# A change to a kernel

A Trainium2 kernel in Tile for eight cores. Each change is traced through the code before it is run; then its result is given, and at the end why.

## The inputs

From the reference program:

~~~python
kernel_name = 'mk_adj_resnorm_d1_adj_1024_871dae'
_drawn_inputs = setup_float32
def setup_float32(seed: int = 0):
    np.random.seed(seed)
    _w = jnp.asarray
    def _rec_inputs():
        import jax
        import jax.numpy as jnp
        _gk = jax.random.key(0)
        x = -0.0002928 + 1 * jax.random.normal(jax.random.fold_in(_gk, 1), (4096, 1024), jnp.float32)
        _a = jax.random.bernoulli(jax.random.fold_in(_gk, 2), 0.00195312, (4096, 4096))
        _af = _a.astype(jnp.float32)
        adj = _af
        return x, adj
    x, adj = _rec_inputs()
    def _L0_gnn_setup():
        import jax, jax.numpy as jnp
        import numpy as np
        N = 4096
        D_IN = 1024
        H = 16
        DH = D_IN // H
        ALPHA = 0.2
        MASK_VAL = -65500.0
        key = jax.random.key(0)
        ks = jax.random.split(key, 7)
        x = jax.random.normal(ks[0], (N, D_IN), dtype=jnp.float32)
        adj = jax.random.randint(ks[1], (N, N), 0, 2).astype(jnp.float32)
        s = 1.0 / np.sqrt(D_IN)
        W_seq = jax.random.normal(ks[2], (D_IN, D_IN), dtype=jnp.float32) * s
        a1 = jax.random.normal(ks[3], (DH,), dtype=jnp.float32) / np.sqrt(DH)
        a2 = jax.random.normal(ks[4], (DH,), dtype=jnp.float32) / np.sqrt(DH)
        W_out = jax.random.normal(ks[5], (D_IN, D_IN), dtype=jnp.float32) * s
        b_out = jax.random.normal(ks[6], (D_IN,), dtype=jnp.float32) * 0.01
        return {'x': x, 'adj': adj, 'W_seq': W_seq, 'a1': a1, 'a2': a2, 'W_out': W_out, 'b_out': b_out}
    _L0_gnn_all = _L0_gnn_setup()
    _L0_gnn_in = {k: v for k, v in _L0_gnn_all.items() if k in ('W_seq', 'a1', 'a2', 'W_out', 'b_out', )}
    del _L0_gnn_all
    return {
        "x": x,
        "adj": adj,
        "L0_gnn_W_seq": _L0_gnn_in["W_seq"],
        "L0_gnn_a1": _L0_gnn_in["a1"],
        "L0_gnn_a2": _L0_gnn_in["a2"],
        "L0_gnn_W_out": _L0_gnn_in["W_out"],
        "L0_gnn_b_out": _L0_gnn_in["b_out"],
    }
def setup_float32(seed=0):
    import zlib
    import numpy as np
    out = dict(_drawn_inputs(seed))
    spreads = {}
    factors = {'L0_gnn_b_out': 6.668}
    for name, (base, spread) in spreads.items():
        noise = np.random.default_rng([zlib.crc32(name.encode()), seed]).standard_normal(out[name].shape)
        drawn = base * np.exp(spread * noise) if base else spread * noise
        out[name] = jnp.asarray(drawn.astype(out[name].dtype))
    for name, factor in factors.items():
        out[name] = (out[name] * factor).astype(out[name].dtype)
    return out
def setup_inputs():
    return {k: jnp.asarray(v).astype(jnp.bfloat16) for k, v in setup_float32(0).items()}
~~~

## The kernel

This version passes the check below.

~~~python
from collections import deque
import concourse.bass as bass
from concourse import mybir
from concourse.masks import make_identity
from concourse.replica_groups import get_cc_xor_peer_info
ALU = mybir.AluOpType
ACTF = mybir.ActivationFunctionType
AX = mybir.AxisListType
BF = mybir.dt.bfloat16
F32 = mybir.dt.float32
F16 = mybir.dt.float16
U32 = mybir.dt.uint32
U16 = mybir.dt.uint16
N, D, H, DH = 4096, 1024, 16, 64
RT = 4
ET = 9
K = 32
F = D + 2 * H
ALPHA = 0.2
GROUPS = [list(range(8))]
def input_shard_spec():
    r = ("core_a", "core_b", "hbm")
    return {"x": (r, None), "adj": (r, None)}
def _rank0_route(arm):
    rank = arm.logical % 8
    peer = get_cc_xor_peer_info(arm.logical, rank, node_id_4=arm.node_id_4)
    route = dict(pid=peer.peer_pid, routing_id=peer.peer_routing_id, dma_engine_mask=peer.peer_dma_mask)
    return rank, route
def _arrivals_at_rank0():
    return [bin(get_cc_xor_peer_info(r, r, node_id_4=0).peer_dma_mask).count("1") for r in range(1, 8)]
def kernel(tc, ins, outs):
    nc = tc.nc
    x, adj = ins["x"], ins["adj"]
    w_seq, w_out = ins["L0_gnn_W_seq"], ins["L0_gnn_W_out"]
    a1, a2, b_out = ins["L0_gnn_a1"], ins["L0_gnn_a2"], ins["L0_gnn_b_out"]
    out = outs[0]
    table = nc.dram_tensor("seq_table", [8, 512, F], U16)
    table_rows = table[:, :, :].flatten().rearrange("(a b) -> a b", b=F)
    lands = [nc.dram_tensor(f"land{t}", [8, 128, D], BF) for t in range(RT)]
    on0 = nc.sync.partition_id() == 0
    ET_ = mybir.EngineType
    ordered = {ET_.PE, ET_.Activation, ET_.DVE, ET_.Pool}
    with (
        tc.sbuf_pool(name="const", bufs=1) as cp,
        tc.sbuf_pool(name="work", bufs=1) as wp,
        tc.psum_pool(name="big", bufs=3) as pb,
        tc.psum_pool(name="small", bufs=2) as ps,
        tc.manual_schedule(engines=ordered),
    ):
        nc.scalar.preload_act_table_set("natural_log_exp_and_others")
        xt = [cp.tile([128, D], BF, name=f"x{t}") for t in range(RT)]
        wseq = wp.tile([128, 8, D], BF, name="wseq", tag="b16", bufs=2)
        WT = wp.tile([128, 8, 8, 128], BF, name="WT", tag="b16", bufs=2)
        ad = [wp.tile([128, N], BF, name=f"ad{t}", tag="b8", bufs=10) for t in range(RT)]
        wv = w_seq[:, :].rearrange("(k p) n -> p k n", p=128)
        def load_x(t):
            nc.sync.dma_start(out=xt[t][:], in_=x[t * 128:(t + 1) * 128, :])
        def load_adj(t):
            nc.sync.dma_start(out=ad[t][:], in_=adj[t * 128:(t + 1) * 128, :])
        acol = cp.tile([128, 2], BF, name="acol")
        load_adj(0)
        load_x(0)
        for q in range(4):
            nc.sync.dma_start(out=wseq[:, 2 * q:2 * q + 2, :], in_=wv[:, 2 * q:2 * q + 2, :])
            if q == 0:
                for i, av in enumerate((a1, a2)):
                    for hh in range(2):
                        nc.sync.dma_start(out=acol[hh * DH:(hh + 1) * DH, i:i + 1], in_=av[:].unsqueeze(1))
        for t in range(1, RT):
            load_x(t)
        for t in range(1, RT):
            load_adj(t)
        bo = cp.tile([2, D], BF, name="bo")
        nc.vector.memset(bo[:], 1.0)
        nc.scalar.dma_start(out=bo[0:1, :], in_=b_out[:].unsqueeze(0))
        ident = cp.tile([128, 128], BF, name="ident")
        make_identity(nc, ident[:])
        ablk = cp.tile([128, 2, 2], BF, name="ablk")
        nc.vector.memset(ablk[:], 0.0)
        seg_iota = cp.tile([128, 256], BF, name="seg_iota")
        nc.gpsimd.iota(seg_iota[:], [[1, 256]], base=1, channel_multiplier=0, allow_small_or_imprecise_dtypes=True)
        seg_base = cp.tile([128, 16, 8], F32, name="seg_base")
        nc.gpsimd.iota(seg_base[:], [[256, 16], [0, 8]], base=0, channel_multiplier=0, allow_small_or_imprecise_dtypes=True)
        upper = cp.tile([128, 128], BF, name="upper")
        nc.gpsimd.memset(upper[:], 1.0)
        nc.gpsimd.affine_select(out=upper[:], in_=upper[:], compare_op=ALU.is_gt, fill=0.0, base=0, pattern=[[1, 128]], channel_multiplier=-1)
        iota_e = cp.tile([128, ET * 128], F16, name="iota_e")
        nc.gpsimd.iota(iota_e[:], [[1, ET * 128]], base=0, channel_multiplier=0, allow_small_or_imprecise_dtypes=True)
        iota_k = cp.tile([128, K], F32, name="iota_k")
        nc.gpsimd.iota(iota_k[:], [[1, K]], base=0, channel_multiplier=0, allow_small_or_imprecise_dtypes=True)
        epos = cp.tile([128, ET], F32, name="epos")
        nc.gpsimd.iota(epos[:], [[128, ET]], base=0, channel_multiplier=1, allow_small_or_imprecise_dtypes=True)
        ones_r = cp.tile([2, 128], BF, name="ones_r")
        nc.vector.memset(ones_r[:], 1.0)
        ones32 = cp.tile([32, 128], F32, name="ones32")
        nc.vector.memset(ones32[:], 1.0)
        identf = cp.tile([128, 128], F32, name="identf")
        nc.vector.tensor_copy(identf[:], ident[:])
        V = cp.tile([128, RT, K + 1 + H], F32, name="V")
        mine = cp.tile([128, RT, F], U16, name="mine")
        s2v = mine[:, :, D:F].bitcast(F32)
        s2own = cp.tile([128, RT, H], F32, name="s2own")
        s2all = cp.tile([128, 8, RT, H], F32, name="s2all")
        wa = cp.tile([128, 8, 2, 8, 2], BF, name="wa")
        wout = wp.tile([128, 8, D], BF, name="wout", tag="b16", bufs=2)
        xT = [None] * RT
        def x_transpose(t):
            pt = ps.tile([128, 8, 128], BF, name="sm")
            for k in range(8):
                nc.tensor.transpose(pt[:, k, :], xt[t][:, k * 128:(k + 1) * 128], ident[:])
            xT[t] = wp.tile([128, 8, 128], BF, name=f"xT{t}")
            nc.scalar.copy(xT[t][:], pt[:])
        def fold_scores(fill):
            pwa = ps.tile([128, 8, 8, 2, 2], F32, name="sm")
            for g in range(4):
                pt = pb.tile([128, 2, 8, 128], BF, name="mm")
                for kk in range(2):
                    for c in range(8):
                        nc.tensor.transpose(pt[:, kk, c, :], wseq[:, 2 * g + kk, c * 128:(c + 1) * 128], ident[:])
                nc.scalar.copy(WT[:, 2 * g, :, :], pt[:, 0, :, :])
                nc.scalar.copy(WT[:, 2 * g + 1, :, :], pt[:, 1, :, :])
                if g:
                    fold_mm(pwa, g - 1)
            project_seq(0)
            fold_mm(pwa, 3)
            fill(4)
            for q in range(2):
                nc.vector.tensor_copy(wa[:, :, q, :, :], pwa[:, :, :, q, :])
        def fold_mm(pwa, g):
            for k in (2 * g, 2 * g + 1):
                for c in range(8):
                    nc.tensor.matmul(pwa[:, k, c, :, :].rearrange("p a b -> p (a b)"), WT[:, k, c, :], ablk[:].rearrange("p a b -> p (a b)"), start=True, stop=True)
        def project_seq(t):
            sq = pb.tile([128, D], F32, name="mm")
            for k in range(8):
                for hf in range(2):
                    nc.tensor.matmul(sq[:, hf * 512:(hf + 1) * 512], xT[t][:, k, :], wseq[:, k, hf * 512:(hf + 1) * 512], start=(k == 0), stop=(k == 7))
            dst = mine[:, t, 0:D].bitcast(BF)
            nc.scalar.copy(dst.rearrange("p (d h) -> p h d", h=H), sq[:].rearrange("p (h d) -> p h d", h=H))
        def project_scores(t):
            sp = ps.tile([128, 2, H], F32, name="sm")
            for k in range(8):
                nc.tensor.matmul(sp[:].rearrange("p a b -> p (a b)"), xT[t][:, k, :], wa[:, k, :, :, :].rearrange("p q c b -> p (q c b)"), start=(k == 0), stop=(k == 7))
            nc.scalar.copy(s2v[:, t, :], sp[:, 1, :])
            nc.scalar.copy(s2own[:, t, :], sp[:, 1, :])
            nc.scalar.copy(V[:, t, K + 1:], sp[:, 0, :])
        st = [dict() for _ in range(RT)]
        s1e = [cp.tile([128, ET, H], F32, name=f"s1e{t}") for t in range(RT)]
        jidx = [cp.tile([128, ET], U32, name=f"ji{t}") for t in range(RT)]
        onehot = [cp.tile([128, ET, 128], BF, name=f"oh{t}") for t in range(RT)]
        def encode(t, eng, lo=0, hi=16):
            e3 = ad[t][:].rearrange("p (s c) -> p s c", s=16)[:, lo:hi, :]
            eng.tensor_tensor(e3, e3, seg_iota[:].unsqueeze(1).to_broadcast([128, hi - lo, 256]), ALU.mult)
        def segment(t, s):
            if s == 0:
                st[t]["sl"] = wp.tile([128, 16, 8], F32, name="sl", bufs=2)
            nc.vector.max(st[t]["sl"][:, s, :], ad[t][:, s * 256:(s + 1) * 256])
        def slots(t):
            sl = st[t]["sl"]
            mk = wp.tile([128, 16, 8], F32, name="mk", bufs=2)
            deg = wp.tile([128, 1], F32, name="deg", bufs=4)
            degb = wp.tile([128, 1], BF, name="degb", bufs=4)
            half = wp.tile([128, 1], F32, name="half", bufs=4)
            nc.vector.tensor_scalar(mk[:], sl[:], 0.0, None, ALU.is_gt)
            yield 1
            nc.vector.tensor_reduce(deg[:], mk[:].rearrange("p a b -> p (a b)"), AX.X, ALU.add)
            nc.vector.tensor_tensor(mk[:], mk[:], seg_base[:], ALU.mult)
            nc.vector.tensor_copy(degb[:], deg[:])
            nc.vector.tensor_tensor(sl[:], sl[:], mk[:], ALU.add)
            nc.vector.tensor_scalar(half[:], deg[:], 0.5, -0.5, ALU.mult, ALU.add)
            st[t].update(degb=degb, half=half)
            yield 1
            cur = sl[:].rearrange("p a b -> p (a b)")
            for r in range(K // 8):
                nc.vector.max(V[:, t, 8 * r:8 * r + 8], cur)
                yield 1
                if r < K // 8 - 1:
                    nx = wp.tile([128, 128], F32, name="nx", bufs=4)
                    nc.vector.match_replace(nx[:], V[:, t, 8 * r:8 * r + 8], cur, 0.0)
                    cur = nx[:]
                    yield 1
        def ranges(t):
            half = st[t]["half"]
            po = ps.tile([128, 512], F32, name="sm")
            nc.tensor.matmul(po[:, 0:1], upper[:], st[t]["degb"][:], start=True, stop=True)
            yield 1
            nmid = wp.tile([128, 1], F32, name="nmid", bufs=4)
            nc.vector.scalar_tensor_tensor(nmid[:], po[:, 0:1], -1.0, half[:], ALU.mult, ALU.subtract)
            nc.vector.tensor_copy(V[:, t, K:K + 1], po[:, 0:1])
            dist = wp.tile([128, ET * 128], F16, name="dist", bufs=2)
            nc.scalar.activation(dist[:], iota_e[:], ACTF.Abs, bias=nmid[:])
            vh = wp.tile([128, 2, K + 1 + H], BF, name="vh", bufs=2)
            yield 1
            nc.vector.tensor_copy(vh[:, 0, :], V[:, t, :])
            yield 1
            nc.vector.tensor_tensor(vh[:, 1, :], V[:, t, :], vh[:, 0, :], ALU.subtract)
            yield 3
            OT = wp.tile([128, ET, 128], BF, name="OT", bufs=2)
            nc.vector.tensor_scalar(OT[:].rearrange("p a b -> p (a b)"), dist[:], half[:], None, ALU.is_le)
            st[t].update(OT=OT, vh=vh)
        def spread(t):
            OT, vh = st[t]["OT"], st[t]["vh"]
            ev = ps.tile([128, ET, K + 1 + H], F32, name="sm")
            for e in range(ET):
                for q in range(2):
                    nc.tensor.matmul(ev[:, e, :], OT[:, e, :], vh[:, q, :], start=(q == 0), stop=(q == 1))
            pt = pb.tile([128, 2048], BF, name="mm")
            for e in range(ET):
                nc.tensor.transpose(pt[:, e * 128:(e + 1) * 128], OT[:, e, :], ident[:])
            nc.scalar.copy(s1e[t][:], ev[:, :, K + 1:])
            nc.scalar.copy(onehot[t][:].rearrange("p a b -> p (a b)"), pt[:, 0:ET * 128])
            st[t]["ev"] = ev
            yield 5
        def pick(t):
            ev = st[t]["ev"]
            ke = wp.tile([128, ET], F32, name="ke", bufs=2)
            nc.vector.tensor_tensor(ke[:], epos[:], ev[:, :, K], ALU.subtract)
            yield 1
            sel = wp.tile([128, ET, K], F32, name="sel", bufs=2)
            nc.vector.tensor_tensor(sel[:], iota_k[:].unsqueeze(1).to_broadcast([128, ET, K]), ke[:].unsqueeze(2).to_broadcast([128, ET, K]), ALU.is_equal)
            yield 1
            nc.vector.tensor_tensor(sel[:], sel[:], ev[:, :, 0:K], ALU.mult)
            yield 1
            jf = wp.tile([128, ET], F32, name="jf", bufs=2)
            nc.vector.tensor_reduce(jf[:], sel[:], AX.X, ALU.add)
            yield 1
            nc.vector.tensor_scalar(jidx[t][:], jf[:], 1.0, 0.0, ALU.subtract, ALU.max)
        mbc = cp.tile([128, 2 * H], F32, name="mbc")
        def score_range():
            mm2 = wp.tile([128, 2, H], F32, name="mm2")
            s2r = s2all[:].rearrange("p r t h -> p h (r t)")
            nc.vector.tensor_reduce(mm2[:, 1, :], s2r, AX.X, ALU.min)
            nc.vector.tensor_reduce(mm2[:, 0, :], s2r, AX.X, ALU.max)
            nc.vector.tensor_scalar(mm2[:, 1, :], mm2[:, 1, :], -1.0, None, ALU.mult)
            pm = ps.tile([32, 128], F32, name="sm")
            nc.tensor.transpose(pm[:], mm2[:].rearrange("p a b -> p (a b)"), identf[:])
            yield 3
            mx = wp.tile([32, 1], F32, name="mx")
            nc.vector.tensor_reduce(mx[:], pm[:], AX.X, ALU.max)
            yield 1
            dg = wp.tile([32, 32], F32, name="dg")
            nc.vector.tensor_scalar(dg[:], identf[0:32, 0:32], mx[:], None, ALU.mult)
            pm2 = ps.tile([128, 32], F32, name="sm")
            nc.tensor.matmul(pm2[:], ones32[:], dg[:], start=True, stop=True)
            yield 3
            nc.vector.tensor_copy(mbc[:], pm2[:])
        CH = 3
        def gathers(t):
            gs = []
            for c in range(ET // CH):
                G = wp.tile([128, CH, F], U16, name="G", tag="b8", bufs=10)
                for q in range(CH):
                    e = CH * c + q
                    nc.gpsimd.indirect_dma_start(G[:, q, :], None, table_rows, bass.IndirectOffsetOnAxis(ap=jidx[t][:, e:e + 1], axis=0), bounds_check=N - 1, oob_is_err=False)
                gs.append(G)
            st[t]["gs"] = gs
        def weigh(t, parts=1):
            u = wp.tile([128, ET, H], F32, name="u", bufs=2)
            lm = wp.tile([128, ET, H], F32, name="lm", bufs=2)
            w = wp.tile([128, ET, H], BF, name="w", bufs=3)
            st[t]["w"] = w
            nc.vector.tensor_tensor(lm[:], s1e[t][:], mbc[:, 0:H].unsqueeze(1).to_broadcast([128, ET, H]), ALU.add)
            nc.vector.scalar_tensor_tensor(lm[:], lm[:], ALPHA, lm[:], ALU.mult, ALU.max)
            for p in range(parts):
                for c in range(p * 3 // parts, (p + 1) * 3 // parts):
                    cs = slice(CH * c, CH * c + CH)
                    nc.vector.tensor_tensor(u[:, cs, :], st[t]["gs"][c][:, :, D:F].bitcast(F32), s1e[t][:, cs, :], ALU.add)
                ps_ = slice(p * ET // parts, (p + 1) * ET // parts)
                yield 1
                nc.vector.scalar_tensor_tensor(u[:, ps_, :], u[:, ps_, :], ALPHA, u[:, ps_, :], ALU.mult, ALU.max)
                yield 1
                nc.vector.tensor_tensor(u[:, ps_, :], u[:, ps_, :], lm[:, ps_, :], ALU.subtract)
                nc.scalar.activation(w[:, ps_, :], u[:, ps_, :], ACTF.Exp)
                yield 2
        on_pool = [(2, 7), (2, 8), (3, 6), (3, 7), (3, 8)]
        def pool_scale(t):
            for u, e in on_pool:
                if u == t:
                    gv = st[t]["gs"][e // CH][:, e % CH, 0:D].bitcast(BF).rearrange("p (d h) -> p d h", h=H)
                    nc.gpsimd.tensor_tensor(gv, gv, st[t]["w"][:, e, :].unsqueeze(1).to_broadcast([128, DH, H]), ALU.mult)
        def attend(t, e):
            if e == 0:
                st[t]["acc"] = pb.tile([128, D], F32, name="mm")
                st[t]["den"] = ps.tile([128, H], F32, name="sm")
            acc, den, w, G = st[t]["acc"], st[t]["den"], st[t]["w"], st[t]["gs"][e // CH]
            q = e % CH
            gv = G[:, q, 0:D].bitcast(BF).rearrange("p (d h) -> p d h", h=H)
            if (t, e) not in on_pool:
                nc.vector.tensor_tensor(gv, gv, w[:, e, :].unsqueeze(1).to_broadcast([128, DH, H]), ALU.mult)
            for hf in range(2):
                nc.tensor.matmul(acc[:, hf * 512:(hf + 1) * 512], onehot[t][:, e, :], G[:, q, hf * 512:(hf + 1) * 512].bitcast(BF), start=(e == 0), stop=(e == ET - 1))
            nc.tensor.matmul(den[:], onehot[t][:, e, :], w[:, e, :], start=(e == 0), stop=(e == ET - 1))
        def normalize(t):
            rd = wp.tile([128, H], F32, name="rd", bufs=2)
            nc.vector.tensor_scalar(rd[:], st[t]["den"][:], 1e-30, None, ALU.max)
            nc.vector.reciprocal(rd[:], rd[:])
            hid = wp.tile([128, D], BF, name="hid", bufs=2)
            nc.vector.tensor_tensor(hid[:].rearrange("p (h d) -> p d h", h=H), st[t]["acc"][:].rearrange("p (d h) -> p d h", h=H), rd[:].unsqueeze(1).to_broadcast([128, DH, H]), ALU.mult)
            pt = ps.tile([128, 8, 128], BF, name="sm")
            for k in range(8):
                nc.tensor.transpose(pt[:, k, :], hid[:, k * 128:(k + 1) * 128], ident[:])
            hT = wp.tile([128, 8, 128], BF, name="hT", bufs=2)
            nc.scalar.copy(hT[:], pt[:])
            st[t]["hT"] = hT
        def outproj(t, parts, between=lambda: None):
            hT = st[t]["hT"]
            neg = wp.tile([128, D], F32, name="neg")
            ex = wp.tile([128, D], BF, name="ex", bufs=2)
            n = D // parts
            pos = []
            for p in range(parts):
                po = pb.tile([128, n], F32, name="mm")
                pos.append(po)
                for k in range(8):
                    for q in range(0, n, 512):
                        nc.tensor.matmul(po[:, q:q + 512], hT[:, k, :], wout[:, k, p * n + q:p * n + q + 512], start=(k == 0), stop=False)
                for q in range(0, n, 512):
                    nc.tensor.matmul(po[:, q:q + 512], ones_r[:], bo[:, p * n + q:p * n + q + 512], start=False, stop=True)
                sl = slice(p * n, (p + 1) * n)
                nc.scalar.activation(neg[:, sl], po[:], ACTF.Relu, scale=-1.0, bias=1.0)
                between()
                nc.scalar.activation(ex[:, sl], neg[:, sl], ACTF.Exp, scale=-1.0)
            st[t].update(po=pos, ex=ex)
        def residual(t, parts=1):
            po, ex = st[t]["po"], st[t]["ex"]
            y = wp.tile([128, D], BF, name="y", bufs=2)
            sm = wp.tile([128, 6], F32, name="sm6", bufs=2)
            for p in range(parts):
                sl = slice(p * D // parts, (p + 1) * D // parts)
                nc.vector.tensor_tensor(y[:, sl], po[p][:], ex[:, sl], ALU.max)
                nc.vector.scalar_tensor_tensor(y[:, sl], y[:, sl], 1.0, xt[t][:, sl], ALU.mult, ALU.add, accum_out=sm[:, 4 + p:5 + p])
            if parts == 2:
                nc.vector.tensor_tensor(sm[:, 4:5], sm[:, 4:5], sm[:, 5:6], ALU.add)
            nc.vector.tensor_scalar(sm[:, 1:2], sm[:, 4:5], -1.0 / D, None, ALU.mult)
            nc.scalar.activation(ex[:], y[:], ACTF.Square, bias=sm[:, 1:2], accum_out=sm[:, 2:3])
            st[t].update(y=y, sm=sm)
        def variance(t):
            sm = st[t]["sm"]
            nc.vector.tensor_scalar(sm[:, 2:3], sm[:, 2:3], 1.0 / D, 1e-5, ALU.mult, ALU.add)
            nc.scalar.activation(sm[:, 2:3], sm[:, 2:3], ACTF.Ln)
            nc.scalar.activation(sm[:, 3:4], sm[:, 2:3], ACTF.Exp, scale=-0.5)
        def scale(t):
            y, sm = st[t]["y"], st[t]["sm"]
            o = wp.tile([128, D], BF, name="o", bufs=3)
            nc.vector.tensor_scalar(o[:], y[:], sm[:, 1:2], sm[:, 3:4], ALU.add, ALU.mult)
            st[t]["o"] = o
        with tc.collective(replica_groups=GROUPS, shared_outs=[table[:, :, :], s2all[:]], sems=RT + 1) as cc:
            def send(t):
                return cc.remote_dma_broadcast_einops(table[:, t * 128:(t + 1) * 128, :], mine[:, t, :], remote_sem=cc.sems[t], repeat="R p f -> S R p f")
            fillers = deque()
            def fill(n):
                for _ in range(n):
                    if fillers:
                        fillers.popleft()()
            def run(*stages):
                for stage in stages:
                    for n in stage:
                        fill(n)
            def merge(*stages):
                live = list(stages)
                while live:
                    for stage in list(live):
                        n = next(stage, None)
                        if n is None:
                            live.remove(stage)
                        else:
                            yield n - 1
            def queue_tile(t, enc):
                if enc:
                    for lo in range(8 if t == 3 else 0, 16, 4):
                        fillers.append(lambda lo=lo: encode(t, nc.vector, lo, lo + 4))
                for q in range(16):
                    fillers.append(lambda q=q: segment(t, q))
            def project(t):
                project_seq(t)
                project_scores(t)
            x_transpose(0)
            queue_tile(0, True)
            fill(4)
            for hh in range(2):
                nc.vector.tensor_copy(ablk[hh * DH:(hh + 1) * DH, :, hh], acol[hh * DH:(hh + 1) * DH, :])
            fill(99)
            run(slots(0))
            queue_tile(1, True)
            fold_scores(fill)
            project_scores(0)
            inc = send(0)
            encode(3, nc.gpsimd, 0, 8)
            for t in range(1, RT):
                x_transpose(t)
            project(1)
            send(1)
            project(2)
            send(2)
            project(3)
            inc2 = cc.remote_dma_broadcast_einops(s2all[:].rearrange("p r t h -> p r (t h)"), s2own[:].rearrange("p t h -> p (t h)"), remote_sem=cc.sems[RT], repeat="R p f -> S p R f")
            send(3)
            fill(99)
            queue_tile(2, True)
            run(slots(1))
            fill(99)
            queue_tile(3, True)
            run(slots(2), merge(ranges(0), ranges(1)), spread(0), merge(pick(0), spread(1)))
            cc.wait_inc(cc.sems[RT], inc2, acquire=[s2all[:]])
            fill(99)
            rng = score_range()
            fillers.extend([lambda: next(rng, None)] * 4)
            run(merge(pick(1), slots(3)))
            fill(99)
            for t in range(RT):
                cc.wait_inc(cc.sems[t], inc, acquire=[table[:, t * 128:(t + 1) * 128, :]])
        arrivals = _arrivals_at_rank0()
        out_v = out[:, :].rearrange("(r t p) f -> t r p f", t=RT, p=128)
        gathers(0)
        gathers(1)
        nc.gpsimd.dma_start(out=wout[:], in_=w_out[:, :].rearrange("(k p) n -> p k n", p=128))
        with tc.collective(replica_groups=GROUPS, shared_outs=[l[:, :, :] for l in lands], sems=RT + 6) as cc:
            def ship(t):
                o = st[t]["o"]
                for arm in tc.SwitchCoreId([mybir.EngineType.Pool], n=128):
                    rank, route = _rank0_route(arm)
                    if rank:
                        cc.remote_dma(lands[t][rank, :, :], o[:], remote_sem=cc.sems[t + rank - 1 if t == RT - 1 else t], **route)
                    elif t == 0:
                        cc.wait_entry_barrier(synchronizes=[lands[t][:, :, :]])
                nc.sync.dma_start(out=out_v[t][0], in_=o[:], cond=on0, cond_hint=True)
            def store(t):
                if t < RT - 1:
                    for arm in tc.SwitchCoreId([mybir.EngineType.Pool], n=128):
                        if arm.logical % 8 == 0:
                            cc.wait_inc(cc.sems[t], sum(arrivals), acquire=[lands[t][:, :, :]])
                    nc.sync.dma_start(out=out_v[t][1:8], in_=lands[t][1:8, :, :], cond=on0, cond_hint=True)
                else:
                    for r in range(1, 8):
                        for arm in tc.SwitchCoreId([mybir.EngineType.Pool], n=128):
                            if arm.logical % 8 == 0:
                                cc.wait_inc(cc.sems[t + r - 1], arrivals[r - 1], acquire=[lands[t][r, :, :]])
                        nc.sync.dma_start(out=out_v[t][r], in_=lands[t][r, :, :], cond=on0, cond_hint=True)
            attends = deque(lambda e=e: attend(0, e) for e in range(ET))
            first = weigh(0, 3)
            fillers.extend(([lambda: next(first, None)] * 3 + [lambda: attends.popleft()()] * 3) * 3)
            run(merge(ranges(2), ranges(3)), spread(2), pick(2), spread(3), pick(3))
            fill(99)
            gathers(2)
            gathers(3)
            run(weigh(1))
            for e in range(2):
                attend(1, e)
            normalize(0)
            for e in range(2, ET):
                attend(1, e)
            run(weigh(2))
            pool_scale(2)
            outproj(0, 1)
            for t in range(1, RT + 1):
                def edges(lo, hi):
                    if t + 1 < RT:
                        for e in range(lo, hi):
                            attend(t + 1, e)
                edges(0, 1)
                if t > 1:
                    variance(t - 2)
                edges(1, 2)
                if t == RT - 1:
                    outproj(t - 1, 1, lambda: normalize(t))
                elif t < RT:
                    normalize(t)
                edges(2, 3)
                if t > 1:
                    scale(t - 2)
                    ship(t - 2)
                edges(3, 6)
                if t + 2 < RT:
                    run(weigh(t + 2))
                    pool_scale(t + 2)
                edges(6, 9)
                if t > 1:
                    store(t - 2)
                residual(t - 1, 2 if t == RT else 1)
                if t < RT and t != RT - 2:
                    outproj(t, 2 if t == RT - 1 else 1)
            variance(RT - 1)
            scale(RT - 1)
            ship(RT - 1)
            store(RT - 1)
~~~

## The check

Each version is built for the chip and then run in the instruction-level simulator with its race detector on. The run must end, and the outputs must be finite and agree with the reference within bounds. A version can fail by a data race, a semaphore race, a deadlock, NaN or inf, wrong values, a read of memory that it has not written, or a refusal by the build. The simulator fills memory that was never written with NaN and refuses most reads of bytes that still belong to an earlier tile. Tile gives a tile its slot at its first write; tiles of one tag take their slots in the order in which the code first writes them, while other ready work may be reordered; a deadlock over slots is found when the kernel is built.

## Change 1, to the kernel above

~~~diff
--- before.py
+++ after.py
@@ -17,6 +17,11 @@
 K = 32
 F = D + 2 * H
 ALPHA = 0.2
+MASK = 65500.0
+ZS = 2
+ZR = 8 * ZS
+ZF = D + H + 16
+SPREAD = 40.0
 GROUPS = [list(range(8))]
 def input_shard_spec():
     r = ("core_a", "core_b", "hbm")
@@ -37,7 +42,13 @@
     table = nc.dram_tensor("seq_table", [8, 512, F], U16)
     table_rows = table[:, :, :].flatten().rearrange("(a b) -> a b", b=F)
     lands = [nc.dram_tensor(f"land{t}", [8, 128, D], BF) for t in range(RT)]
-    on0 = nc.sync.partition_id() == 0
+    zpart = nc.dram_tensor("zero_partials", [8, ZR, ZF], BF)
+    s2h = nc.dram_tensor("score2_by_head", [H, N], F32)
+    s1d = nc.dram_tensor("score1_by_tile", [RT, 128, H], F32)
+    fin = nc.dram_tensor("dense_rows", [RT, 128, D], BF)
+    landf = nc.dram_tensor("dense_all", [8, RT, 128, D], BF)
+    rank = nc.sync.partition_id()
+    on0 = rank == 0
     ET_ = mybir.EngineType
     ordered = {ET_.PE, ET_.Activation, ET_.DVE, ET_.Pool}
     with (
@@ -79,7 +90,7 @@
         nc.vector.memset(ablk[:], 0.0)
         seg_iota = cp.tile([128, 256], BF, name="seg_iota")
         nc.gpsimd.iota(seg_iota[:], [[1, 256]], base=1, channel_multiplier=0, allow_small_or_imprecise_dtypes=True)
-        seg_base = cp.tile([128, 16, 8], F32, name="seg_base")
+        seg_base = cp.tile([128, 16, 8], BF, name="seg_base")
         nc.gpsimd.iota(seg_base[:], [[256, 16], [0, 8]], base=0, channel_multiplier=0, allow_small_or_imprecise_dtypes=True)
         upper = cp.tile([128, 128], BF, name="upper")
         nc.gpsimd.memset(upper[:], 1.0)
@@ -96,6 +107,20 @@
         nc.vector.memset(ones32[:], 1.0)
         identf = cp.tile([128, 128], F32, name="identf")
         nc.vector.tensor_copy(identf[:], ident[:])
+        ones_f = cp.tile([128, 128], F32, name="ones_f")
+        nc.gpsimd.memset(ones_f[:], 1.0)
+        ones_b = cp.tile([128, 128], BF, name="ones_b")
+        nc.gpsimd.memset(ones_b[:], 1.0)
+        minus = cp.tile([128, ZR], BF, name="minus")
+        nc.gpsimd.memset(minus[:], -1.0)
+        degs = cp.tile([128, RT], F32, name="degs")
+        esum = cp.tile([128, 2], F32, name="esum")
+        zfb = cp.tile([128, RT + 1], BF, name="zfb")
+        nc.gpsimd.memset(zfb[:], 0.0)
+        zone = cp.tile([128, RT, ZS], F32, name="zone")
+        zbad = cp.tile([128, 1], F32, name="zbad")
+        s1zone = cp.tile([128, ZS * H], F32, name="s1zone")
+        s1zall = cp.tile([128, 8, ZS * H], F32, name="s1zall")
         V = cp.tile([128, RT, K + 1 + H], F32, name="V")
         mine = cp.tile([128, RT, F], U16, name="mine")
         s2v = mine[:, :, D:F].bitcast(F32)
@@ -153,24 +178,25 @@
             eng.tensor_tensor(e3, e3, seg_iota[:].unsqueeze(1).to_broadcast([128, hi - lo, 256]), ALU.mult)
         def segment(t, s):
             if s == 0:
-                st[t]["sl"] = wp.tile([128, 16, 8], F32, name="sl", bufs=2)
+                st[t]["sl"] = wp.tile([128, 16, 8], BF, name="sl", bufs=RT)
             nc.vector.max(st[t]["sl"][:, s, :], ad[t][:, s * 256:(s + 1) * 256])
         def slots(t):
             sl = st[t]["sl"]
-            mk = wp.tile([128, 16, 8], F32, name="mk", bufs=2)
-            deg = wp.tile([128, 1], F32, name="deg", bufs=4)
+            mk = wp.tile([128, 16, 8], BF, name="mk", bufs=2)
+            slg = wp.tile([128, 16, 8], F32, name="slg", bufs=2)
+            deg = degs[:, t:t + 1]
             degb = wp.tile([128, 1], BF, name="degb", bufs=4)
             half = wp.tile([128, 1], F32, name="half", bufs=4)
             nc.vector.tensor_scalar(mk[:], sl[:], 0.0, None, ALU.is_gt)
             yield 1
-            nc.vector.tensor_reduce(deg[:], mk[:].rearrange("p a b -> p (a b)"), AX.X, ALU.add)
+            nc.vector.tensor_reduce(deg, mk[:].rearrange("p a b -> p (a b)"), AX.X, ALU.add)
             nc.vector.tensor_tensor(mk[:], mk[:], seg_base[:], ALU.mult)
-            nc.vector.tensor_copy(degb[:], deg[:])
-            nc.vector.tensor_tensor(sl[:], sl[:], mk[:], ALU.add)
-            nc.vector.tensor_scalar(half[:], deg[:], 0.5, -0.5, ALU.mult, ALU.add)
+            nc.vector.tensor_copy(degb[:], deg)
+            nc.vector.tensor_tensor(slg[:], sl[:], mk[:], ALU.add)
+            nc.vector.tensor_scalar(half[:], deg, 0.5, -0.5, ALU.mult, ALU.add)
             st[t].update(degb=degb, half=half)
             yield 1
-            cur = sl[:].rearrange("p a b -> p (a b)")
+            cur = slg[:].rearrange("p a b -> p (a b)")
             for r in range(K // 8):
                 nc.vector.max(V[:, t, 8 * r:8 * r + 8], cur)
                 yield 1
@@ -244,6 +270,117 @@
             nc.tensor.matmul(pm2[:], ones32[:], dg[:], start=True, stop=True)
             yield 3
             nc.vector.tensor_copy(mbc[:], pm2[:])
+        zb = wp.tile([128, 8 * D], BF, name="zb", tag="b16", bufs=2)
+        zoff = [0]
+        def carve(parts, n, dt=BF):
+            m = n * (2 if dt == F32 else 1)
+            a = zb[0:parts, zoff[0]:zoff[0] + m]
+            zoff[0] += m
+            return a.bitcast(F32) if dt == F32 else a
+        def by_head(ap):
+            return ap.rearrange("p (s h) -> p s h", h=H)
+        zsb, zr = carve(ZR, ZF), carve(ZR, ZF)
+        zoneT = carve(ZR, RT * 128).rearrange("p (t i) -> p t i", t=RT)
+        zwide = carve(128, RT * ZR).rearrange("p (t s r) -> p t s r", t=RT, s=ZS)
+        W = [carve(128, ZR * H) for t in range(RT)]
+        def enc_sums():
+            for hf in range(2):
+                c = slice(2048 * (1 - hf), 2048 * (2 - hf))
+                nc.scalar.activation(zb[:, 0:2048], ad[3][:, c], ACTF.Copy, accum_out=esum[:, hf:hf + 1])
+        def zero_rows():
+            zr1 = wp.tile([128, RT, ZS, H], F32, name="zr1")
+            nc.vector.tensor_scalar(zfb[:, 0:3], degs[:, 0:3], 0.0, None, ALU.is_equal)
+            nc.vector.tensor_tensor(esum[:, 0:1], esum[:, 0:1], esum[:, 1:2], ALU.add)
+            yield 1
+            nc.vector.tensor_scalar(zfb[:, 3:4], esum[:, 0:1], 0.0, None, ALU.is_equal)
+            pz = pb.tile([128, 512], F32, name="mm")
+            nc.tensor.matmul(pz[:, 0:RT + 1], upper[:], zfb[:], start=True, stop=False)
+            for k in range(1, RT + 1):
+                nc.tensor.matmul(pz[:, k:RT + 1], ones_b[:], zfb[:, 0:RT + 1 - k], start=False, stop=(k == RT))
+            yield 3
+            for s in range(ZS):
+                nc.vector.scalar_tensor_tensor(zone[:, :, s], pz[:, 0:RT], float(s), zfb[:, 0:RT], ALU.is_equal, ALU.mult)
+            nc.vector.tensor_scalar(zbad[:], pz[:, RT:RT + 1], float(ZS), None, ALU.is_gt)
+            yield 1
+            for s in range(ZS):
+                nc.vector.tensor_tensor(zr1[:, :, s, :], V[:, :, K + 1:], zone[:, :, s:s + 1].to_broadcast([128, RT, H]), ALU.mult)
+            pz = pb.tile([128, 512], F32, name="mm")
+            for t in range(RT):
+                nc.tensor.matmul(pz[:, 0:ZS * H], ones_f[:], zr1[:, t, :, :].rearrange("p s h -> p (s h)"), start=(t == 0), stop=(t == RT - 1))
+            yield 3
+            nc.vector.tensor_copy(s1zone[:], pz[:, 0:ZS * H])
+        def check_edges():
+            st[0]["chk"] = chk = pb.tile([ZR, 512], F32, name="mm")
+            for t in range(RT):
+                for c in range(8):
+                    nc.tensor.matmul(chk[:], ones_b[:, 0:ZR], ad[t][:, c * 512:(c + 1) * 512], start=(t == 0 and c == 0), stop=False)
+            for t in range(RT):
+                nc.tensor.matmul(chk[:, 0:128], minus[:], st[t]["sl"][:].rearrange("p a b -> p (a b)"), start=False, stop=False)
+        def check_counts():
+            over = wp.tile([128, 3, RT], F32, name="over")
+            ovb = wp.tile([128, RT], BF, name="ovb")
+            nc.vector.tensor_tensor(over[:, 0, :], degs[:], V[:, :, K], ALU.add)
+            nc.vector.tensor_scalar(over[:, 1, :], degs[:], float(K), zbad[:], ALU.is_gt, ALU.add)
+            yield 1
+            nc.vector.tensor_scalar(over[:, 0, :], over[:, 0, :], float(ET * 128), None, ALU.is_gt)
+            yield 1
+            nc.vector.tensor_tensor(ovb[:], over[:, 0, :], over[:, 1, :], ALU.add)
+            chk = st[0]["chk"]
+            nc.tensor.matmul(chk[:, 0:RT], ones_b[:, 0:ZR], ovb[:], start=False, stop=True)
+            missed = carve(ZR, 1, F32)
+            junk = carve(ZR, 512)
+            nc.scalar.activation(junk, chk[:], ACTF.Copy, accum_out=missed)
+            rng = carve(ZR, H, F32)
+            nc.vector.tensor_tensor(rng, mbc[0:ZR, 0:H], mbc[0:ZR, H:2 * H], ALU.add)
+            yield 1
+            wide = carve(ZR, 1, F32)
+            nc.vector.tensor_reduce(wide, rng, AX.X, ALU.max)
+            yield 1
+            nc.vector.tensor_scalar(wide, wide, SPREAD, None, ALU.is_gt)
+            yield 1
+            nc.vector.tensor_tensor(zsb[:, D + H:D + H + 1], wide, missed, ALU.add)
+        def zero_partials():
+            zm = carve(128, ZR * H, F32)
+            nc.vector.tensor_tensor(by_head(zm), by_head(s1zall[:].rearrange("p r f -> p (r f)")), mbc[:, 0:H].unsqueeze(1).to_broadcast([128, ZR, H]), ALU.add)
+            am = carve(128, RT * H, F32)
+            nc.vector.tensor_tensor(by_head(am), s2own[:], mbc[:, 0:H].unsqueeze(1).to_broadcast([128, RT, H]), ALU.subtract)
+            A, C = carve(128, RT * H), carve(128, RT * H)
+            nc.scalar.activation(A, am, ACTF.Exp)
+            nc.scalar.activation(C, am, ACTF.Exp, scale=ALPHA)
+            ba, ea = carve(128, ZR * H, F32), carve(128, ZR * H, F32)
+            nc.vector.tensor_scalar(ba, zm, 1.0 - ALPHA, 0.0, ALU.mult, ALU.min)
+            nc.vector.tensor_scalar(ea, zm, ALPHA - 1.0, 0.0, ALU.mult, ALU.min)
+            B, E = carve(128, ZR * H), carve(128, ZR * H)
+            nc.scalar.activation(B, ba, ACTF.Exp)
+            nc.scalar.activation(E, ea, ACTF.Exp)
+            yield 2
+            ce = [carve(128, ZR * H) for _ in range(2)]
+            for t in range(RT):
+                for q, (o, a, b) in enumerate(((W[t], A, B), (ce[t % 2], C, E))):
+                    nc.vector.tensor_tensor(by_head(o), by_head(b), a[:, t * H:(t + 1) * H].unsqueeze(1).to_broadcast([128, ZR, H]), ALU.mult)
+                yield 1
+                nc.vector.tensor_tensor(W[t], W[t], ce[t % 2], ALU.max)
+            yield 1
+            pn = pb.tile([ZR, H, DH], F32, name="mm")
+            for h in range(H):
+                for t in range(RT):
+                    nc.tensor.matmul(pn[:, h, :], by_head(W[t])[:, :, h], mine[:, t, 0:D].bitcast(BF).rearrange("p (d h) -> p d h", h=H)[:, :, h], start=(t == 0), stop=(t == RT - 1))
+            pd = ps.tile([ZR, ZR, H], F32, name="sm")
+            for t in range(RT):
+                nc.tensor.matmul(pd[:].rearrange("p s h -> p (s h)"), ones_b[:, 0:ZR], W[t], start=(t == 0), stop=(t == RT - 1))
+            nc.scalar.copy(zsb[:, 0:D].rearrange("p (d h) -> p h d", h=H), pn[:])
+            yield 3
+            dz = carve(ZR, ZR * H, F32)
+            nc.vector.tensor_tensor(by_head(dz), pd[:], identf[0:ZR, 0:ZR].unsqueeze(2).to_broadcast([ZR, ZR, H]), ALU.mult)
+            yield 1
+            with nc.allow_low_precision("denominator partials are summed in float32 and rounded once"):
+                nc.vector.tensor_reduce(zsb[:, D:D + H], dz.rearrange("p (s h) -> p h s", h=H), AX.X, ALU.add)
+        def zero_map():
+            nc.vector.tensor_copy(zwide, zone[:].unsqueeze(3).to_broadcast([128, RT, ZS, 8]))
+            pt = ps.tile([ZR, RT, 128], BF, name="sm")
+            for t in range(RT):
+                nc.tensor.transpose(pt[:, t, :], zwide[:, t, :, :].rearrange("p s r -> p (s r)"), ident[:])
+            nc.scalar.copy(zoneT, pt[:])
         CH = 3
         def gathers(t):
             gs = []
@@ -288,21 +425,31 @@
             if (t, e) not in on_pool:
                 nc.vector.tensor_tensor(gv, gv, w[:, e, :].unsqueeze(1).to_broadcast([128, DH, H]), ALU.mult)
             for hf in range(2):
-                nc.tensor.matmul(acc[:, hf * 512:(hf + 1) * 512], onehot[t][:, e, :], G[:, q, hf * 512:(hf + 1) * 512].bitcast(BF), start=(e == 0), stop=(e == ET - 1))
-            nc.tensor.matmul(den[:], onehot[t][:, e, :], w[:, e, :], start=(e == 0), stop=(e == ET - 1))
+                nc.tensor.matmul(acc[:, hf * 512:(hf + 1) * 512], onehot[t][:, e, :], G[:, q, hf * 512:(hf + 1) * 512].bitcast(BF), start=(e == 0), stop=False)
+            nc.tensor.matmul(den[:], onehot[t][:, e, :], w[:, e, :], start=(e == 0), stop=False)
+        def add_zero_rows(t):
+            acc, den = st[t]["acc"], st[t]["den"]
+            for hf in range(2):
+                nc.tensor.matmul(acc[:, hf * 512:(hf + 1) * 512], zoneT[:, t, :], zr[:, hf * 512:(hf + 1) * 512], start=False, stop=True)
+            nc.tensor.matmul(den[:], zoneT[:, t, :], zr[:, D:D + H], start=False, stop=True)
         def normalize(t):
+            add_zero_rows(t)
             rd = wp.tile([128, H], F32, name="rd", bufs=2)
             nc.vector.tensor_scalar(rd[:], st[t]["den"][:], 1e-30, None, ALU.max)
             nc.vector.reciprocal(rd[:], rd[:])
             hid = wp.tile([128, D], BF, name="hid", bufs=2)
             nc.vector.tensor_tensor(hid[:].rearrange("p (h d) -> p d h", h=H), st[t]["acc"][:].rearrange("p (d h) -> p d h", h=H), rd[:].unsqueeze(1).to_broadcast([128, DH, H]), ALU.mult)
+            st[t]["hid"] = hid
+            hidden_T(t)
+        def hidden_T(t):
+            hid = st[t]["hid"]
             pt = ps.tile([128, 8, 128], BF, name="sm")
             for k in range(8):
                 nc.tensor.transpose(pt[:, k, :], hid[:, k * 128:(k + 1) * 128], ident[:])
             hT = wp.tile([128, 8, 128], BF, name="hT", bufs=2)
             nc.scalar.copy(hT[:], pt[:])
             st[t]["hT"] = hT
-        def outproj(t, parts, between=lambda: None):
+        def outproj(t, parts, between=lambda: None, wout=wout):
             hT = st[t]["hT"]
             neg = wp.tile([128, D], F32, name="neg")
             ex = wp.tile([128, D], BF, name="ex", bufs=2)
@@ -344,7 +491,17 @@
             o = wp.tile([128, D], BF, name="o", bufs=3)
             nc.vector.tensor_scalar(o[:], y[:], sm[:, 1:2], sm[:, 3:4], ALU.add, ALU.mult)
             st[t]["o"] = o
-        with tc.collective(replica_groups=GROUPS, shared_outs=[table[:, :, :], s2all[:]], sems=RT + 1) as cc:
+        def dense(buf, hid, xf):
+            wo = buf[:].rearrange("p (k n) -> p k n", k=8)
+            nc.sync.dma_start(out=wo, in_=w_out[:, :].rearrange("(k p) n -> p k n", p=128))
+            st[RT:] = [dict(hid=hid)]
+            xt[RT:] = [xf]
+            hidden_T(RT)
+            outproj(RT, 1, wout=wo)
+            residual(RT)
+            variance(RT)
+            scale(RT)
+        with tc.collective(replica_groups=GROUPS, shared_outs=[table[:, :, :], s2all[:], s1zall[:]], sems=RT + 2) as cc:
             def send(t):
                 return cc.remote_dma_broadcast_einops(table[:, t * 128:(t + 1) * 128, :], mine[:, t, :], remote_sem=cc.sems[t], repeat="R p f -> S R p f")
             fillers = deque()
@@ -400,7 +557,10 @@
             run(slots(1))
             fill(99)
             queue_tile(3, True)
-            run(slots(2), merge(ranges(0), ranges(1)), spread(0), merge(pick(0), spread(1)))
+            enc_sums()
+            run(slots(2), merge(ranges(0), ranges(1), zero_rows()), spread(0), merge(pick(0), spread(1)))
+            inc3 = cc.remote_dma_broadcast_einops(s1zall[:], s1zone[:], remote_sem=cc.sems[RT + 1], repeat="R p f -> S p R f")
+            check_edges()
             cc.wait_inc(cc.sems[RT], inc2, acquire=[s2all[:]])
             fill(99)
             rng = score_range()
@@ -409,12 +569,13 @@
             fill(99)
             for t in range(RT):
                 cc.wait_inc(cc.sems[t], inc, acquire=[table[:, t * 128:(t + 1) * 128, :]])
+            cc.wait_inc(cc.sems[RT + 1], inc3, acquire=[s1zall[:]])
         arrivals = _arrivals_at_rank0()
         out_v = out[:, :].rearrange("(r t p) f -> t r p f", t=RT, p=128)
         gathers(0)
         gathers(1)
         nc.gpsimd.dma_start(out=wout[:], in_=w_out[:, :].rearrange("(k p) n -> p k n", p=128))
-        with tc.collective(replica_groups=GROUPS, shared_outs=[l[:, :, :] for l in lands], sems=RT + 6) as cc:
+        with tc.collective(replica_groups=GROUPS, shared_outs=[l[:, :, :] for l in lands] + [zpart[:, :, :]], sems=RT + 7) as cc:
             def ship(t):
                 o = st[t]["o"]
                 for arm in tc.SwitchCoreId([mybir.EngineType.Pool], n=128):
@@ -439,7 +600,12 @@
             attends = deque(lambda e=e: attend(0, e) for e in range(ET))
             first = weigh(0, 3)
             fillers.extend(([lambda: next(first, None)] * 3 + [lambda: attends.popleft()()] * 3) * 3)
-            run(merge(ranges(2), ranges(3)), spread(2), pick(2), spread(3), pick(3))
+            run(merge(ranges(2), ranges(3)), merge(spread(2), check_counts()), pick(2), zero_partials(), spread(3), pick(3))
+            zero_map()
+            incz = cc.remote_dma_broadcast_einops(zpart[:, :, :], zsb, remote_sem=cc.sems[RT + 6], repeat="R p f -> S R p f")
+            cc.wait_inc(cc.sems[RT + 6], incz, acquire=[zpart[:, :, :]])
+            for s in range(ZS):
+                nc.sync.dma_start(out=zr[s * 8:(s + 1) * 8, :], in_=zpart[:, bass.ds(rank * ZS + s, 1), :].squeeze(1))
             fill(99)
             gathers(2)
             gathers(3)
@@ -483,3 +649,65 @@
             scale(RT - 1)
             ship(RT - 1)
             store(RT - 1)
+        pf = pb.tile([1, 512], F32, name="mm")
+        nc.tensor.matmul(pf[:, 0:1], zr[:, D + H:D + H + 1], ones_b[0:ZR, 0:1], start=True, stop=True)
+        flag = cp.tile([1, 1], U32, name="flag")
+        nc.vector.tensor_scalar(flag[:], pf[0:1, 0:1], 0.0, None, ALU.is_gt)
+        rv = nc.values_load(flag[0:1, 0:1], min_val=0, max_val=1)
+        with tc.If(rv > 0):
+            bufA = wp.tile([128, 8 * D], BF, name="bufA", tag="b16", bufs=2)
+            bufB = wp.tile([128, 8 * D], BF, name="bufB", tag="b16", bufs=2)
+            rows = [wp.tile([128, RT, D], BF, name=f"rows{r}", tag="b8", bufs=10) for r in range(8)]
+            am1 = wp.tile([128, N], BF, name="am1", tag="b8", bufs=10)
+            prob = wp.tile([128, N], BF, name="prob", tag="b8", bufs=10)
+            for r in range(8):
+                nc.sync.dma_start(out=rows[r][:].bitcast(U16), in_=table[r, :, 0:D].rearrange("(t p) f -> p t f", p=128))
+            nc.sync.dma_start(out=s1d[:, :, :].rearrange("t p h -> p t h"), in_=V[:, :, K + 1:])
+            s2T = bufB[0:H, :].bitcast(F32)
+            for c in range(4):
+                pt = pb.tile([H, 8, 128], F32, name="mm")
+                for q in range(8):
+                    nc.tensor.transpose(pt[:, q, :], s2all[:, 2 * c + q // RT, q % RT, :], identf[:])
+                nc.scalar.copy(s2T[:, c * 1024:(c + 1) * 1024], pt[:].rearrange("p a b -> p (a b)"))
+            nc.sync.dma_start(out=s2h[:, :], in_=s2T)
+            s2b, sc = bufA[:].bitcast(F32), bufB[:].bitcast(F32)
+            s1c = wp.tile([128, H], F32, name="s1c")
+            stat = wp.tile([128, 3], F32, name="stat")
+            hidf = wp.tile([128, D], BF, name="hid", bufs=2)
+            xf = wp.tile([128, D], BF, name="ex", bufs=2)
+            with tc.For_i(0, RT, 1) as i:
+                nc.sync.dma_start(out=am1[:], in_=adj[bass.ds(i * 128, 128), :])
+                nc.sync.dma_start(out=xf[:], in_=x[bass.ds(i * 128, 128), :])
+                nc.sync.dma_start(out=s1c[:], in_=s1d[bass.ds(i, 1), :, :].squeeze(0))
+                nc.vector.tensor_scalar(am1[:], am1[:], 1.0, None, ALU.subtract)
+                for h in range(H):
+                    nc.sync.dma_start(out=s2b, in_=s2h[h:h + 1, :].to_broadcast([128, N]))
+                    nc.vector.tensor_scalar(sc, s2b, s1c[:, h:h + 1], None, ALU.add)
+                    nc.vector.scalar_tensor_tensor(sc, sc, ALPHA, sc, ALU.mult, ALU.max)
+                    nc.vector.scalar_tensor_tensor(sc, am1[:], MASK, sc, ALU.mult, ALU.add)
+                    nc.vector.tensor_reduce(stat[:, 0:1], sc, AX.X, ALU.max)
+                    nc.vector.tensor_scalar(stat[:, 0:1], stat[:, 0:1], -1.0, None, ALU.mult)
+                    nc.scalar.activation(prob[:], sc, ACTF.Exp, bias=stat[:, 0:1], accum_out=stat[:, 1:2])
+                    nc.vector.reciprocal(stat[:, 2:3], stat[:, 1:2])
+                    acc = pb.tile([128, 512], F32, name="mm")
+                    for c in range(4):
+                        pt = ps.tile([128, 8, 128], BF, name="sm")
+                        for q in range(8):
+                            j = 8 * c + q
+                            nc.tensor.transpose(pt[:, q, :], prob[:, j * 128:(j + 1) * 128], ident[:])
+                        pT = wp.tile([128, 8, 128], BF, name="hT", bufs=2)
+                        nc.scalar.copy(pT[:], pt[:])
+                        for q in range(8):
+                            j = 8 * c + q
+                            nc.tensor.matmul(acc[:, 0:DH], pT[:, q, :], rows[j // RT][:, j % RT, :].rearrange("p (d h) -> p d h", h=H)[:, :, h], start=(j == 0), stop=(j == 31))
+                    nc.vector.tensor_scalar(hidf[:, h * DH:(h + 1) * DH], acc[:, 0:DH], stat[:, 2:3], None, ALU.mult)
+                dense(bufA, hidf, xf)
+                nc.sync.dma_start(out=fin[bass.ds(i, 1), :, :].squeeze(0), in_=st[RT]["o"][:])
+            done = bufB[:, 0:RT * D].rearrange("p (t f) -> p t f", t=RT)
+            nc.sync.dma_start(out=done, in_=fin[:, :, :].rearrange("t p f -> p t f"))
+            with tc.collective(replica_groups=GROUPS, shared_outs=[landf[:, :, :, :]], sems=1) as cc:
+                for t in range(RT):
+                    inc = cc.remote_dma_broadcast_einops(landf[:, t, :, :], done[:, t, :], remote_sem=cc.sems[0], repeat="R p f -> S R p f")
+                cc.wait_inc(cc.sems[0], RT * inc, acquire=[landf[:, :, :, :]])
+            for t in range(RT):
+                nc.sync.dma_start(out=out_v[t], in_=landf[:, t, :, :])
~~~

### Trace

1. The hunks, in order.
- Constants: ZS=2, ZR=16, ZF=1056.
- DRAM: `zpart`, `s2h`, `s1d`, `fin`, `landf`; `rank` is named.
- `seg_base` becomes BF. New const tiles: `ones_f`, `ones_b`, `minus`, `degs`, `esum`, `zfb`, `zone`, `zbad`, `s1zone`, `s1zall`.
- `sl`: BF, 4 bufs; `mk`: BF; new `slg`; `deg` is now a column of `degs`.
- `zb` (tag b16) is carved into pieces. New helpers: `enc_sums`, `zero_rows`, `check_edges`, `check_counts`, `zero_partials`, `zero_map`.
- `attend` loses its stop; `add_zero_rows` closes the groups inside `normalize`.
- Collectives: sems RT+2 and RT+7; one broadcast and wait added to each.
- Tail: flag matmul, `values_load`, and an `If` with a dense fallback.

2. `slots` precision. `mk*seg_base` reaches 15*256=3840, and multiples of 256 up to that are exact in bf16. `sl` holds at most 256, also exact. The sum goes to the F32 `slg`, and `cur` starts there. Degrees are F32. Values are unchanged.

3. Does `check_edges` read `st[3]["sl"]` before it exists? `queue_tile(3)` leaves 2 encodes and 16 segments, 18 fillers. `slots(2)` yields 1,1 and seven more, 9 fills. The merge gives 2+2 from `ranges` and 0+2+0+2 from `zero_rows`, 8 more, making 17; `spread(0)` yields 5, so the 18th runs. All encodes and segments of tile 3 are issued before `check_edges()`, and `slots` no longer overwrites `sl`.

4. `enc_sums` is issued before the DVE encodes of `ad[3]` columns 2048..4095. It therefore sums raw ones there and pool-encoded values in the lower half. Only `esum == 0` is used, true exactly for an empty row either way. The later encodes wait on this read through Tile's tracking.

5. `zero_rows` by hand. `upper[p,m]=1` for m>p, so `pz[:,t]` gets the count of earlier empty rows in tile t; for k=1..4 the `ones_b` matmuls add the totals of tiles before t. Column 4 is the core's total, since `zfb[:,4]` is 0. `degs[:,0:3]` is complete because `slots(2)` runs before the merge. Zones 0 and 1 go to `zone`, and `zbad` is total>2. The empty-row expectation is about 4096*e^-8, or 1.4 over all cores.

6. Only `pz[:,4:5]` gets `stop=True`; columns 0..3 are read with no stop. Is the value final? The Trainium skill's PSUM page says the last-matmul flag has no observable effect on hardware, and the hardware allows a synchronised read in mid-group. On the chip the same covers `chk`, where stop falls on columns 0:4. Bits are set by the starting matmul over all columns used.

7. Carve offsets in bf16 elements: zsb 0, zr 1056, zoneT 2112, zwide 2624, W 2688..3712, check pieces to 4260, zm 4772, am 4900, A and C 5028, ba and ea 6052, B and E 6564, ce 7076, dz 7588. The tile has 8192. All F32 pieces start on even elements.

8. `zsb` columns 1041..1055 are never assigned by name, yet the broadcast sends all 1056. Are they unwritten bytes? `enc_sums` wrote `zb[:, 0:2048]` on all partitions, so they hold finite leftovers. Nothing reads those columns of `zr`. `zr` itself is filled by two DMAs of 8 rows each.

9. Index check. `s1zall` is (r, s), so row r*2+s of `zsb` belongs to core r, slot s. Core `rank` reads `zpart[:, rank*2+s, :]` into `zr[s*8+src]`; `zwide` is (s, r) and repeats `zone` over 8 sources. `zoneT[:, t, :]` is [16,128] against [16,512]: the sum over sources lands on the empty row, and other rows gain 0.

10. Weights. With M in `mbc`, zm=s1+M, am=s2-M: A·B is exp(am)·exp(min(0.8zm,0)) and C·E is exp(0.2am)·exp(min(-0.8zm,0)). Each equals exp of a leaky branch minus lrelu(zm); their max is the leaky value. `pd` is reduced through the identity diagonal. The formula matches an unmasked softmax, which a constant mask leaves.

11. The flag. `chk` summed is encoded edges minus kept slots, integers far below 2^24 and exact; a ninth edge in a 256-column segment has mean 0.5, so is remote. `ovb` needs the end position over 1152 or degree over 32, which the earlier kernel also could not represent. Range of s2 per head should be far below 40. All 16 rows carry a core's flag, so every core sees the same sum and the `If` is uniform, most likely not taken.

12. PSUM slots, three "mm" and two "sm". `chk` holds one "mm" from the first collective to `junk`; acc(0) and the spread(2) `pt` take the others; `pn` follows the release of `chk` or `pt`, whose last readers are earlier in code. For "sm", den(0) stays and `ev(2)` ends with `pick(2)` before `pd` is written; `zero_map` comes after `pick(3)`. No request precedes the release it needs.

13. b16 order: wseq, WT, zb (at `enc_sums`), wout, then bufB and bufA. wseq's last reader is `project(3)`, before `enc_sums`; zb's last reader is the `pf` matmul, before the `If`. b8: 10 fallback tiles after all G are done. `check_edges` is issued before the gathers that reuse `ad`.

14. SBUF in bytes, tiles padded to 32: const 41472, work 171072 (b16 32768, b8 81920, the rest 56384), total 212544. The Trainium skill gives about 208 KiB usable, 212992. A few hundred bytes remain; tight, but inside.

15. Engines: Pool's new compute is only SBUF memsets; no DVE op takes two PSUM inputs (`dz` is pd with `identf`; zone is pz with `zfb`). The bf16 `tensor_reduce` sits under `allow_low_precision`; `accum_out` targets are F32.

16. Semaphores: second collective uses 0..2, 3..9 and 10, so RT+7=11 suffices; first uses 0..5. Every core sends `zsb` before waiting, and nothing producing `zsb` waits on gathers(2). Rank 0 now broadcasts before its explicit `wait_entry_barrier`; whether the helper minds that is not printed.

17. Weighing: no certain fault was met. The riskiest new access is the broadcast of `zsb` with 15 unnamed columns, closed by the `zb[:, 0:2048]` write in `enc_sums`. Residual risk lies in the narrow SBUF margin, the barrier helper, and the collective built inside `If`. A pass is forecast.

Verdict before the run: it passes the check (chance of passing: 72 in 100).

### Result

The version passed the check.

## Why change 1 passed

A near version read memory that it had not written, or went out of bounds:

~~~text
concourse.bass_interp.WorkerFailure: Worker process crashed during simulation: 1 (exit code 1), 3 (exit code 1), 5 (exit code 1), 6 (exit code 1), 7 (exit code 1), 8 (exit code 1)
Worker 1 raised RuntimeError: Attempt to read data for sbuf tensor V_181 (id: 39) accessed memory that's partially uninitialized
(The other workers' errors are in this exception's `raised`, and on stderr.)
~~~

From that version to this one:

~~~diff
--- before.py
+++ after.py
@@ -601,5 +601,5 @@
             first = weigh(0, 3)
             fillers.extend(([lambda: next(first, None)] * 3 + [lambda: attends.popleft()()] * 3) * 3)
-            run(merge(ranges(2), ranges(3), check_counts()), spread(2), pick(2), zero_partials(), spread(3), pick(3))
+            run(merge(ranges(2), ranges(3)), merge(spread(2), check_counts()), pick(2), zero_partials(), spread(3), pick(3))
             zero_map()
             incz = cc.remote_dma_broadcast_einops(zpart[:, :, :], zsb, remote_sem=cc.sems[RT + 6], repeat="R p f -> S R p f")
~~~

The riskiest place is in `check_counts`: `nc.vector.tensor_tensor(over[:, 0, :], degs[:], V[:, :, K], ALU.add)` reads column `K` of `V` for all four tiles. The only writer is `nc.vector.tensor_copy(V[:, t, K:K + 1], po[:, 0:1])` in `ranges(t)`, placed after that generator's first `yield 1`. Tiles 0 and 1 are written in the first collective. Tiles 2 and 3 are written by `merge(ranges(2), ranges(3))`.

In the near version `check_counts()` was a third stage of that merge. Each round of `merge` calls `next` once per stage. The first round therefore issued the `upper` matmul of tile 2, that of tile 3, and then the read of `V[:, :, K]`, one round before columns 2 and 3 were written. DVE is in `ordered`, so it follows code order. The message names `V` as partially uninitialized. The read is this one: the position of `check_counts()` is all that differs, and this is its only read of `V`.

In the passing version `run` exhausts `merge(ranges(2), ranges(3))` before it starts `merge(spread(2), check_counts())`. All four columns then exist. The rule comes from the code and the message: a dependency orders a read only after writes already issued.

On a chip. No chip run of this version is shown, and a pass in the simulator leaves that open.

The trace in hindsight. The forecast was right, but no step traced who writes `V[:, :, K]` before `check_counts` reads it. Step 11 used the end position as a value, and step 12 followed only PSUM slots across the same `run` line. The two nearest checks were step 3, which replayed the fillers for `sl`, and step 8, which found the writer of the unnamed `zsb` columns. Step 11 gives too short a list for `ovb`: `over[:, 1, :]` also adds `zbad`, so more than two empty rows on a core raise the flag too. Recounted: 18 fillers, a carve end of 7588, and 41472 + 171072 = 212544 bytes. The run settles that the narrow SBUF margin, the broadcast ahead of `wait_entry_barrier` and a build with a collective inside `If` pass the check. It does not print whether the fallback ran. Step 16's barrier doubt rested on a helper that is not printed.

To carry over. When a generator that reads a tensor over all tiles is interleaved with the generators that fill it, check round by round that each slice's writer is issued before the read, not merely started.
